# A change to a kernel

A Trainium2 kernel in Tile for eight cores. Each change is traced through the code before it is run; then its result is given, and at the end why.

## The inputs

From the reference program:

~~~python
kernel_name = 'mk_seq_postln_d1_jaxref_r8_5b0756'
~~~

The reference program's inputs, by name, type and shape, before any split over the cores:

~~~text
L0_attn_x: bfloat16 [32, 256, 128]
L0_attn_W_kv_down: bfloat16 [128, 128]
L0_attn_W_k_up: bfloat16 [128, 128]
L0_attn_W_v_up: bfloat16 [128, 128]
L0_attn_W_q: bfloat16 [128, 128]
L0_attn_W_q_rope: bfloat16 [128, 32]
L0_attn_W_k_rope: bfloat16 [128, 32]
L0_attn_W_o: bfloat16 [128, 128]
L0_ffn_Wg: bfloat16 [128, 8]
L0_ffn_Wu: bfloat16 [8, 128, 256]
L0_ffn_Wd: bfloat16 [8, 256, 128]
L0_ffn_W1: bfloat16 [128, 256]
L0_ffn_W2: bfloat16 [256, 128]
~~~

## The kernel

This version passes the check below.

~~~python
import math
from contextlib import ExitStack
import ml_dtypes
import numpy as np
import concourse.bass as bass
from concourse import mybir
AF = mybir.ActivationFunctionType
ALU = mybir.AluOpType
AX = mybir.AxisListType
BF = mybir.dt.bfloat16
F32 = mybir.dt.float32
I32 = mybir.dt.int32
ET = mybir.EngineType
PSUM = bass.MemoryType.PSUM
NB = 4
T = 256
D = 128
NH = 16
HD = 8
DR = 32
SCALE = 1.0 / math.sqrt(HD + DR)
EPS = 1e-5
def input_shard_spec():
    return {"L0_attn_x": (("core_a", "core_b", "hbm"), None, None)}
def _consts():
    inv = 1.0 / 10000.0 ** (np.arange(0, DR, 2, dtype=np.float32) / DR)
    fr = np.outer(np.arange(T, dtype=np.float32), inv).astype(np.float32)
    cos, sin = np.cos(fr).T, np.sin(fr).T
    tab = np.concatenate([cos, cos, -sin, sin] * 2, axis=0).astype(np.float32)
    p = np.arange(128)
    maskc = np.stack([((p % 64 >= 32) | ((p % 64) // 8 == j)) for j in range(4)], 1).astype(np.float32)
    f32 = np.concatenate([tab, maskc], axis=1)
    sel = np.zeros((128, 2, 128), np.float32)
    for r in range(2):
        for m in range(32):
            for h in range(2):
                sel[64 * h + m, h, 64 * r + 32 + m] = sel[64 * h + 32 + m, h, 64 * r + 32 + m] = 1
    sel = sel.reshape(128, 256)
    return f32, sel.astype(ml_dtypes.bfloat16)
def kernel(tc, ins, outs):
    nc = tc.nc
    out = outs[0]
    x = ins["L0_attn_x"]
    V, A, PE, G, SP = nc.vector, nc.scalar, nc.tensor, nc.gpsimd, nc.sync
    cf_np, sel_np = _consts()
    cf_d = nc.inline_tensor(cf_np, name="cf32")
    sel_d = nc.inline_tensor(sel_np, name="selbf")
    dsc = nc.dram_tensor("cwscratch", [NB, 16, 128], BF)
    with ExitStack() as es:
        sb = es.enter_context(tc.tile_pool(name="sb", bufs=1))
        wk = es.enter_context(tc.tile_pool(name="wk", bufs=2))
        pS = es.enter_context(tc.tile_pool(name="pS", bufs=2, space=PSUM))
        pO = es.enter_context(tc.tile_pool(name="pO", bufs=2, space=PSUM))
        pM = es.enter_context(tc.tile_pool(name="pM", bufs=2, space=PSUM))
        ev = sb.tile([128, NB, 8, 2 * D], BF, name="ev")
        with tc.manual_schedule(), ExitStack() as cs:
            _body(nc, tc, ins, out, x, V, A, PE, G, SP, cf_d, sel_d, dsc, sb, wk, pS, pO, pM, ev, cs)
def _body(nc, tc, ins, out, x, V, A, PE, G, SP, cf_d, sel_d, dsc, sb, wk, pS, pO, pM, ev, cs):
    def mtile(name):
        return pM.tile([128, 512], F32, name=name, tag="m")
    def mbf(name):
        return pM.tile([128, 1024], BF, name=name, tag="m")
    kD = nc.dram_tensor("fbk", [NB, 2, 2, 4, HD, T], BF)
    krD = nc.dram_tensor("fbkr", [NB, DR, T], BF)
    qD = nc.dram_tensor("fbq", [NB, 2, 2, 4, HD, T], BF)
    qrD = nc.dram_tensor("fbr", [NB, DR, T], BF)
    vD = nc.dram_tensor("fbv", [NB, NH, T, HD], BF)
    xn = sb.tile([128, NB, 2, D], BF, name="xn")
    xs = sb.tile([128, NB, 2, D], BF, name="xs")
    xv = x.rearrange("b (p s) d -> p b s d", s=2)
    xnv = x.rearrange("b (s p) d -> p b s d", s=2)
    idt = sb.tile([128, 128], BF, name="idt")
    sel = sb.tile([128, 256], BF, name="sel")
    avg = sb.tile([128, 128], BF, name="avg")
    cf = sb.tile([128, 260], F32, name="cf")
    wkd = sb.tile([128, 128], BF, name="wkd")
    wkr = sb.tile([128, 160], BF, name="wkr")
    wvu = sb.tile([128, 128], BF, name="wvu")
    wq = sb.tile([128, 128], BF, name="wq")
    wqr = sb.tile([128, 32], BF, name="wqr")
    wo = sb.tile([128, 128], BF, name="wo")
    wgb = sb.tile([128, 8], BF, name="wgb")
    wu = sb.tile([128, 9, 256], BF, name="wu")
    wd = sb.tile([128, 9, 2, 128], BF, name="wd")
    wqE = sb.tile([128, 2, 2, 64], BF, name="wqE")
    wkE = sb.tile([128, 2, 2, 64], BF, name="wkE")
    wt = sb.tile([128, 128], BF, name="wt")
    wv = sb.tile([128, 128], BF, name="wv")
    epsb = sb.tile([128, 1], F32, name="epsb")
    vaug = sb.tile([128, 8, NH, 9], BF, name="vaug")
    pwm = sb.tile([128, 2], F32, name="pwm")
    pwn = sb.tile([128, 1], F32, name="pwn")
    pwe = sb.tile([128, 16], F32, name="pwe")
    warm = sb.tile([128, 512], BF, name="warm")
    xT = sb.tile([128, NB, T], BF, name="xT")
    kT = sb.tile([128, NB, 2, T], BF, name="kT")
    qm = sb.tile([128, NB, 2, 4, T], BF, name="qm")
    at = sb.tile([128, NB, 2, NH, HD], BF, name="at")
    aT = sb.tile([128, NB, T], BF, name="aT")
    z = sb.tile([128, NB, 2, D], BF, name="z")
    zT = sb.tile([128, NB, T], BF, name="zT")
    cwb = sb.tile([128, NB, 8, 2, 128], BF, name="cwb")
    cwa = sb.tile([128, NB, 8, 2], BF, name="cwa")
    wg4 = sb.tile([128, 4, 8], BF, name="wg4")
    tr = sb.tile([128, NB, T], BF, name="tr")
    rcp = sb.tile([128, NB, 2, NH], F32, name="rcp")
    badi = sb.tile([1, NB], I32, name="badi")
    onec = sb.tile([128, 1], BF, name="onec")
    cw3 = sb.tile([128, 2, 8], BF, name="cw3")
    yo = sb.tile([128, NB, 2, D], BF, name="yo")
    tab, maskc = cf[:, 0:256], cf[:, 256:260]
    idb = idt[:]
    SP.dma_start(out=xn[:, 0], in_=xnv[:, 0])
    A.dma_start(out=wkr[:, 0:128], in_=ins["L0_attn_W_k_up"][:, :])
    G.memset(idt[:], 0.0)
    G.affine_select(idt[:], idt[:], pattern=[[-1, 128]], compare_op=ALU.not_equal, fill=1.0, base=0, channel_multiplier=1)
    V.memset(warm[:], 0.0)
    V.memset(wqE[:], 0.0)
    V.memset(wkE[:], 0.0)
    SP.dma_start(out=wkd[:], in_=ins["L0_attn_W_kv_down"][:, :])
    A.dma_start(out=wkr[:, 128:160], in_=ins["L0_attn_W_k_rope"][:, :])
    G.dma_start(out=wvu[:], in_=ins["L0_attn_W_v_up"][:, :])
    SP.dma_start(out=wq[:], in_=ins["L0_attn_W_q"][:, :])
    A.dma_start(out=wqr[:], in_=ins["L0_attn_W_q_rope"][:, :])
    G.dma_start(out=sel[:], in_=sel_d[:, :])
    SP.dma_start(out=cf[:], in_=cf_d[:, :])
    A.preload_act_table_set("natural_log_exp_and_others")
    SP.dma_start_transpose(out=xT[:, 1:4].rearrange("d b t -> d (b t)"), in_=x[1:4].rearrange("b t d -> (b t) d"))
    SP.dma_start(out=wo[:], in_=ins["L0_attn_W_o"][:, :])
    SP.dma_start(out=wgb[:], in_=ins["L0_ffn_Wg"][:, :])
    SP.dma_start(out=xs[:], in_=xv)
    for b in range(NB):
        G.memset(vaug[:, 2 * b : 2 * b + 2, :, 8:9], 1.0)
    G.memset(onec[:], 1.0)
    G.memset(avg[:], 1.0 / 128)
    G.memset(pwm[:], -0.5)
    G.memset(pwn[:], -1.0)
    G.memset(pwe[:], math.e)
    V.memset(epsb[:], EPS)
    def dummy(n, k=512):
        dmy = mtile("dmy")
        for _ in range(n):
            PE.matmul(dmy[:, 0:k], warm[:, 0:128], warm[:, 0:k], start=True, stop=True)
    dummy(6)
    def xpose(b):
        px = mbf("px")
        for s in range(2):
            PE.transpose(px[:, s * 128 : s * 128 + 128], xn[:, b, s, :], idb)
        V.tensor_copy(xT[:, b, :], px[:, 0:256])
    def gate_setup():
        pt = mbf("pt")
        PE.transpose(pt[:, 0:128], wo[:], idb)
        woT = sb.tile([128, 128], BF, name="woT")
        V.tensor_copy(woT[:], pt[:, 0:128])
        pg = mtile("pg")
        PE.matmul(pg[:, 0:8], avg[:], wgb[:], start=True, stop=True)
        wgc = sb.tile([128, 8], F32, name="wgc")
        V.tensor_tensor(wgc[:], wgb[:], pg[:, 0:8], op=ALU.subtract)
        V.tensor_copy(wg4[:, 0], wgc[:])
        V.tensor_tensor(wg4[:, 1], wgc[:], wg4[:, 0], op=ALU.subtract)
        return woT
    def gate_setup2(woT):
        pw = mtile("pw")
        PE.matmul(pw[:, 0:8], woT[:], wg4[:, 0], start=True, stop=False)
        PE.matmul(pw[:, 0:8], woT[:], wg4[:, 1], start=False, stop=True)
        V.tensor_copy(wg4[:, 2], pw[:, 0:8])
        V.tensor_tensor(wg4[:, 3], pw[:, 0:8], wg4[:, 2], op=ALU.subtract)
    def proj_t(b):
        ptt = mtile("ptt")
        PE.matmul(ptt[:, 0:256], wt[:], xT[:, b, :], start=True, stop=True)
        V.tensor_tensor(tr[:, b], ptt[:, 0:256], tab, op=ALU.mult)
    qts = {}
    def proj_q(b, g):
        pq = mtile("pq")
        if g == 0:
            qts[b] = wk.tile([128, 2, T], BF, name="qT")
        PE.matmul(pq[:, 0:256], wqE[:, g].rearrange("p r c -> p (r c)"), xT[:, b, :], start=True, stop=False)
        PE.matmul(pq[:, 0:256], sel[:, 0:128], tr[:, b], start=False, stop=True)
        V.tensor_copy(qts[b][:, g], pq[:, 0:256])
    def proj_k(b, g):
        pk = mtile("pk")
        PE.matmul(pk[:, 0:256], wkE[:, g].rearrange("p r c -> p (r c)"), xT[:, b, :], start=True, stop=False)
        PE.matmul(pk[:, 0:256], sel[:, 128:256], tr[:, b], start=False, stop=True)
        V.tensor_copy(kT[:, b, g], pk[:, 0:256])
    def qmask(b, js=(0, 1, 2, 3)):
        for j in js:
            V.tensor_scalar(qm[:, b, :, j, :], qts[b][:], maskc[:, j : j + 1], None, op0=ALU.mult)
    def proj_v(b):
        pv = mtile("pv")
        for qt in range(2):
            PE.matmul(pv[:, qt * 128 : qt * 128 + 128], xT[:, b, qt * 128 : qt * 128 + 128], wv[:], start=True, stop=True)
        E = V.tensor_copy if b == 0 else A.copy
        E(vaug[:, 2 * b : 2 * b + 2, :, 0:8], pv[:, 0:256].rearrange("p (n h d) -> p n h d", n=2, h=NH))
    STEPS = [(b, g, kt, jp) for b in range(NB) for g in range(2) for (kt, jp) in ((0, 0), (0, 1), (1, 0))]
    prs = {}
    pos = {0: pO.tile([128, 512], F32, name="po", tag="o")}
    started = set()
    def scores(i):
        b, g, kt, jp = STEPS[i]
        s = pS.tile([128, 2, 512], F32, name="s")
        for r in range(2):
            rs = slice(64 * r, 64 * r + 64)
            rhs = qm[rs, b, g, 2 * jp : 2 * jp + 2, :] if kt == 0 else qm[rs, b, g, :, 128:256]
            PE.matmul(s[:, r, :], kT[rs, b, g, kt * 128 : kt * 128 + 128], rhs, start=True, stop=True, tile_position=(64 * r, 0))
        pr = wk.tile([128, 2, 512], BF, name="pr", bufs=6)
        A.activation(pr[:], s[:], AF.Exp, scale=SCALE)
        if kt == 0:
            dv = pr[:].rearrange("p r (j q) -> p (r j) q", q=256)[:, :, 0:128]
        else:
            dv = pr[:].rearrange("p r (j q) -> p (r j) q", q=128)
        n = 4 if kt == 0 else 8
        G.affine_select(dv, dv, pattern=[[0, n], [1, 128]], compare_op=ALU.is_ge, fill=0.0, base=0, channel_multiplier=-1)
        prs[i] = pr
    def pv_mm(i):
        b, g, kt, jp = STEPS[i]
        pr = prs.pop(i)
        first = i % 6 == 0
        if first:
            started.add(b)
        if first and b > 0:
            pos[b] = pO.tile([128, 512], F32, name="po", tag="o")
        po = pos[b][:, 0:288].rearrange("p (a h c) -> p a h c", a=2, h=NH)
        for r in range(2):
            for jj in range(2 if kt == 0 else 4):
                h = 8 * g + 4 * r + (2 * jp + jj if kt == 0 else jj)
                if kt == 0:
                    for qt in (1, 0):
                        c = jj * 256 + qt * 128
                        PE.matmul(po[:, qt, h, :], pr[:, r, c : c + 128], vaug[:, 2 * b, h, :], start=first, stop=(qt == 0), skip_group_check=True)
                        first = False
                else:
                    PE.matmul(po[:, 1, h, :], pr[:, r, jj * 128 : jj * 128 + 128], vaug[:, 2 * b + 1, h, :], start=False, stop=True, skip_group_check=True)
        if i % 6 == 5:
            rc = rcp[:, b].unsqueeze(3)
            V.reciprocal(rc, po[:, :, :, 8:9])
            V.tensor_tensor(at[:, b], po[:, :, :, 0:8], rc.to_broadcast([128, 2, NH, HD]), op=ALU.mult)
    cks = {}
    def check_a(b, n):
        rv = rcp[:, b : b + n].rearrange("p b a h -> p (b a h)")
        g1 = wk.tile([128, 32 * n], F32, name=f"g1_{n}")
        g2 = wk.tile([128, 32 * n], BF, name=f"g2_{n}")
        V.tensor_scalar(g1[:], rv, 1e-18, None, op0=ALU.is_gt)
        V.scalar_tensor_tensor(g2[:], rv, 1e18, g1[:], op0=ALU.is_lt, op1=ALU.mult)
        cks[b] = g2
    def check_b(b, n):
        pb = mtile("pb")
        PE.matmul(pb[0:1, 0 : 32 * n], onec[:], cks[b][:], start=True, stop=True)
        gs = wk.tile([1, 1], F32, name="gs")
        V.tensor_reduce(gs[:], pb[0:1, 0 : 32 * n], axis=AX.X, op=ALU.min)
        V.tensor_scalar(badi[:, b : b + 1], gs[:], 127.5, None, op0=ALU.is_lt)
    def guard(b, n):
        bad = nc.values_load(badi[:, b : b + 1], engines=[ET.Pool], min_val=0, max_val=1)
        for bb in range(b, b + n):
            with tc.If(bad != 0):
                exact_attention(bb)
    def exact_attention(b):
        def ft(shape, name, dt=F32):
            return wk.tile(shape, dt, name=name, bufs=1)
        for r in range(2):
            G.dma_start(out=kD[b, :, r].rearrange("g j m t -> (j m) g t"), in_=kT[64 * r : 64 * r + 32, b])
        G.dma_start(out=krD[b], in_=kT[32:64, b, 0])
        G.dma_start(out=qrD[b], in_=qm[32:64, b, 0, 0, :])
        for r in range(2):
            for j in range(4):
                row = 64 * r + 8 * j
                G.dma_start(out=qD[b, :, r, j].rearrange("g m t -> m g t"), in_=qm[row : row + 8, b, :, j, :])
        for a in range(2):
            G.dma_start(out=vD[b][:, a * 128 : a * 128 + 128, :].rearrange("h p d -> p h d"), in_=vaug[:, 2 * b + a, :, 0:8])
        kv = ft([128, 32 * T], "x_kv", BF)
        tmp = ft([128, 16 * T], "x_tmp")
        sc = ft([128, 16 * T], "x_sc")
        m = ft([128, 16 * T], "x_m")
        qr = ft([128, 2, DR], "x_qr", BF)
        q8 = ft([128, 2, NH, HD], "x_q8", BF)
        srope = ft([128, 2, T], "x_srope")
        for a in range(2):
            qs = slice(a * 128, a * 128 + 128)
            G.dma_start(out=qr[:, a, :], in_=qrD[b, :, qs].rearrange("m p -> p m"))
            for h in range(0, NH, 4):
                src = qD[b, h // 8, (h // 4) % 2, :, :, qs].rearrange("j m p -> p (j m)")
                G.dma_start(out=q8[:, a, h : h + 4, :].rearrange("p j m -> p (j m)"), in_=src)
        kr = kv[:].rearrange("p (c k) -> p c k", k=T)
        G.dma_start(out=kr, in_=krD[b].unsqueeze(0).to_broadcast([128, DR, T]))
        t16 = tmp[:].rearrange("p (c k) -> p c k", k=T)
        s16 = sc[:].rearrange("p (c k) -> p c k", k=T)
        m16 = m[:].rearrange("p (c k) -> p c k", k=T)
        for a in range(2):
            for c, o in ((0, t16), (16, s16)):
                G.tensor_tensor(o, kr[:, c : c + 16], qr[:, a, c : c + 16].unsqueeze(2).to_broadcast([128, 16, T]), op=ALU.mult)
            G.tensor_tensor(t16, t16, s16, op=ALU.add)
            for st in (8, 4, 2):
                G.tensor_tensor(t16[:, 0:st], t16[:, 0:st], t16[:, st : 2 * st], op=ALU.add)
            G.tensor_tensor(srope[:, a], t16[:, 0], t16[:, 1], op=ALU.add)
        def halves(t, st):
            return t[:, :, 0:st], t[:, :, st : 2 * st]
        s4, m4, t4 = (u[:].rearrange("p (a h k) -> p a h k", a=2, h=8) for u in (sc, m, tmp))
        k8 = kv[:].rearrange("p (h d k) -> p h d k", h=8, d=4)
        v8 = kv[:].rearrange("p (h k d) -> p h d k", h=8, d=8)
        for g in range(2):
            for d in range(HD):
                if d % 4 == 0:
                    for r in range(2):
                        src = kD[b, g, r, :, d : d + 4, :].rearrange("j d k -> j (d k)")
                        dst = kv[:, 16 * r * T : 16 * (r + 1) * T].rearrange("p (j w) -> p j w", j=4)
                        G.dma_start(out=dst, in_=src.unsqueeze(0).to_broadcast([128, 4, 4 * T]))
                for a in range(2):
                    o = s4 if d == 0 else t4
                    q = q8[:, a, 8 * g : 8 * g + 8, d : d + 1].to_broadcast([128, 8, T])
                    G.tensor_tensor(o[:, a], k8[:, :, d % 4], q, op=ALU.mult)
                G.tensor_tensor(sc[:], sc[:], srope[:].unsqueeze(2).to_broadcast([128, 2, 8, T]) if d == 0 else tmp[:], op=ALU.add)
            G.tensor_copy(m16[:, :, 0:1], s16[:, :, 0:1])
            G.tensor_tensor(s16, s16, m16[:, :, 0:1].to_broadcast([128, 16, T]), op=ALU.subtract)
            G.affine_select(s4, s4, pattern=[[128, 2], [0, 8], [-1, T]], compare_op=ALU.is_ge, fill=0.0, base=0, channel_multiplier=1)
            G.tensor_copy(m[:], sc[:])
            st = T // 2
            while st:
                lo, hi = halves(m16, st)
                G.tensor_tensor(hi, hi, lo, op=ALU.subtract)
                G.tensor_scalar(hi, hi, 0.0, None, op0=ALU.max)
                G.tensor_tensor(lo, lo, hi, op=ALU.add)
                st //= 2
            G.tensor_tensor(s16, s16, m16[:, :, 0:1].to_broadcast([128, 16, T]), op=ALU.subtract)
            G.tensor_scalar(sc[:], sc[:], SCALE, None, op0=ALU.mult)
            G.tensor_tensor(sc[:], pwe[:, 0:1].to_broadcast([128, 16 * T]), sc[:], op=ALU.pow)
            G.affine_select(s4, s4, pattern=[[128, 2], [0, 8], [-1, T]], compare_op=ALU.is_ge, fill=0.0, base=0, channel_multiplier=1)
            lo, hi = halves(s16, T // 2)
            G.tensor_tensor(halves(m16, T // 2)[0], lo, hi, op=ALU.add)
            st = T // 4
            while st:
                lo, hi = halves(m16, st)
                G.tensor_tensor(lo, lo, hi, op=ALU.add)
                st //= 2
            G.tensor_tensor(m16[:, :, 0:1], m16[:, :, 0:1], pwn[:].unsqueeze(2).to_broadcast([128, 16, 1]), op=ALU.pow)
            G.tensor_tensor(s16, s16, m16[:, :, 0:1].to_broadcast([128, 16, T]), op=ALU.mult)
            tv, mv = (u[:].rearrange("p (h d k) -> p h d k", h=8, d=8) for u in (tmp, m))
            tr8 = tmp[:].rearrange("p (c k) -> p c k", c=64)
            for a in range(2):
                for c in range(0, T, 64):
                    if c % 128 == 0:
                        G.dma_start(out=kv[:].rearrange("p (h w) -> p h w", h=8), in_=vD[b, 8 * g : 8 * g + 8, c : c + 128].rearrange("h k d -> h (k d)").unsqueeze(0).to_broadcast([128, 8, 128 * HD]))
                    w = s4[:, a, :, c : c + 64].unsqueeze(2).to_broadcast([128, 8, 8, 64])
                    G.tensor_tensor(mv if c else tv, v8[:, :, :, c % 128 : c % 128 + 64], w, op=ALU.mult)
                    if c:
                        G.tensor_tensor(tmp[:], tmp[:], m[:], op=ALU.add)
                st = 32
                while st:
                    lo, hi = halves(tr8, st)
                    G.tensor_tensor(lo, lo, hi, op=ALU.add)
                    st //= 2
                G.tensor_copy(at[:, b, a, 8 * g : 8 * g + 8, :].rearrange("p h d -> p (h d)"), tr8[:, :, 0])
    def fin1(b):
        pa = mbf("pa")
        for qt in range(2):
            PE.transpose(pa[:, qt * 128 : qt * 128 + 128], at[:, b, qt].rearrange("p h d -> p (h d)"), idb)
        if b < 2:
            V.tensor_copy(aT[:, b], pa[:, 0:256])
        else:
            A.copy(aT[:, b], pa[:, 0:256])
    fst = {}
    nds = {}
    def fin2a(b):
        pw = mtile("pw")
        av = aT[:, b].rearrange("h (p s) -> h s p", s=2)
        xTv = xT[:, b].rearrange("h (p s) -> h s p", s=2)
        for s in range(2):
            PE.matmul(pw[:, s * 128 : s * 128 + 128], av[:, s, :], wo[:], start=True, stop=True)
        for s in range(2):
            lg = pw[:, 256 + s * 8 : 264 + s * 8]
            PE.matmul(lg, xTv[:, s, :], wg4[:, 0], start=True, stop=False)
            PE.matmul(lg, xTv[:, s, :], wg4[:, 1], start=False, stop=False)
            PE.matmul(lg, av[:, s, :], wg4[:, 2], start=False, stop=False)
            PE.matmul(lg, av[:, s, :], wg4[:, 3], start=False, stop=True)
        lg = pw[:, 256:272].rearrange("p (s e) -> p s e", s=2)
        u = wk.tile([128, 2, D], F32, name="u")
        V.tensor_tensor(u[:], pw[:, 0:256].rearrange("p (s d) -> p s d", s=2), xs[:, b], op=ALU.add)
        st = wk.tile([128, 2, 6], F32, name="st")
        mv = wk.tile([128, 2, 2], F32, name="mv")
        for s in range(2):
            V.bn_stats(st[:, s], u[:, s])
        mx = wk.tile([128, 2, 8], F32, name="mx")
        for s in range(2):
            V.max(mx[:, s], lg[:, s])
        for s in range(2):
            V.bn_aggr(mv[:, s], st[:, s])
        dl = wk.tile([128, 2, 8], F32, name="dl")
        mk = wk.tile([128, 2, 8], F32, name="mk")
        if b < 1:
            V.tensor_tensor(dl[:], lg, mx[:, :, 0:1].to_broadcast([128, 2, 8]), op=ALU.subtract)
        else:
            V.tensor_tensor(dl[:], lg, mx[:, :, 0:1].to_broadcast([128, 2, 8]), op=ALU.is_ge)
            nd = wk.tile([128, 2, 1], F32, name="nd")
            V.tensor_tensor(nd[:], mx[:, :, 0:1], mx[:, :, 1:2], op=ALU.subtract)
            nds[b] = nd
        V.tensor_tensor(mk[:], lg, mx[:, :, 1:2].to_broadcast([128, 2, 8]), op=ALU.is_ge)
        fst[b] = [u, mv, dl, mk]
    def fin2b(b):
        u, mv, dl, mk = fst[b]
        rs = wk.tile([128, 2, 1], F32, name="rs")
        if b < 2:
            A.activation(rs[:], mv[:, :, 1:2], AF.Ln, bias=epsb[:])
            A.activation(rs[:], rs[:], AF.Exp, scale=-0.5)
        else:
            V.tensor_scalar(rs[:], mv[:, :, 1:2], EPS, None, op0=ALU.add)
            G.tensor_tensor(rs[:], rs[:], pwm[:].unsqueeze(2), op=ALU.pow)
        fst[b].append(rs)
    def fin2c(b):
        u, mv, dl, mk, rs = fst[b]
        if b < 1:
            V.tensor_tensor(dl[:], dl[:], rs[:].to_broadcast([128, 2, 8]), op=ALU.mult)
        else:
            V.tensor_tensor(nds[b][:], nds[b][:], rs[:], op=ALU.mult)
        for s in range(2):
            V.tensor_scalar(z[:, b, s], u[:, s], mv[:, s, 0:1], rs[:, s, 0:1], op0=ALU.subtract, op1=ALU.mult)
        ex = wk.tile([128, 2, 8], F32, name="ex")
        fst[b].append(ex)
    def fin2d(b):
        u, mv, dl, mk, rs, ex = fst[b]
        if b < 1:
            A.activation(ex[:], dl[:], AF.Exp)
        else:
            nd = nds[b]
            w2 = wk.tile([128, 2, 1], F32, name="w2")
            A.activation(nd[:], nd[:], AF.Tanh, scale=0.5)
            V.tensor_tensor(ex[:], dl[:], nd[:].to_broadcast([128, 2, 8]), op=ALU.mult)
            V.tensor_scalar(w2[:], nd[:], -0.5, 0.5, op0=ALU.mult, op1=ALU.add)
            for s in range(2):
                V.scalar_tensor_tensor(cw3[:, s] if b == 3 else cwa[:, b, :, s], mk[:, s], w2[:, s], ex[:, s], op0=ALU.mult, op1=ALU.add)
            return
        V.tensor_tensor(ex[:], ex[:], mk[:], op=ALU.mult)
        sm = wk.tile([128, 2], F32, name="sm")
        V.reduce_sum(sm[:], ex[:], axis=AX.X)
        V.reciprocal(sm[:], sm[:])
        V.tensor_tensor(cwa[:, b].rearrange("p e s -> p s e"), ex[:], sm[:].unsqueeze(2).to_broadcast([128, 2, 8]), op=ALU.mult)
    def fin3(b):
        pz = mbf("pz")
        for s in range(2):
            PE.transpose(pz[:, s * 128 : s * 128 + 128], z[:, b, s], idb)
        if b < 2:
            V.tensor_copy(zT[:, b], pz[:, 0:256])
        else:
            A.copy(zT[:, b], pz[:, 0:256])
    def cw3b(k):
        return cwb[:, 3].rearrange("q e s p -> q (e s p)")[:, k * 512 : k * 512 + 512].rearrange("q (e p) -> q e p", e=4)
    def fin4(b):
        pc = mbf("pc")
        PE.transpose(pc[0:16, 0:128], cw3[:].rearrange("p s e -> p (s e)") if b == 3 else cwa[:, b].rearrange("p e s -> p (e s)"), idb)
        cwT = wk.tile([16, 128], BF, name="cwT")
        V.tensor_copy(cwT[:], pc[0:16, 0:128])
        if b == 3:
            SP.dma_start(out=dsc[b], in_=cwT[:])
            for k in range(4):
                SP.dma_start(out=cw3b(k).rearrange("q e p -> q (e p)"), in_=dsc[b, 4 * k : 4 * k + 4].flatten().unsqueeze(0).to_broadcast([128, 512]))
            return
        SP.dma_start(out=dsc[b], in_=cwT[:])
        SP.dma_start(out=cwb[:, b].rearrange("q e s p -> q (e s p)"), in_=dsc[b].flatten().unsqueeze(0).to_broadcast([128, 2048]))
    UNITS = [("ex", 0, e) for e in (0, 2, 4)] + [("sh", 0, 0), ("ex", 0, 6)] + [("ex", 1, e) for e in (0, 2, 4, 6)]
    UNITS += [("ex", 2, 0), ("ex", 2, 2), ("ex", 2, 4), ("ex", 2, 6), ("sh", 1, 0)]
    UNITS += [("hf", s, e) for s in range(2) for e in (0, 4)]
    POOL_UNITS = (4, 6)
    hts = {}
    pys = {}
    def up(i):
        kind, a, e = UNITS[i]
        pu = pS.tile([128, 2, 512], F32, name="s")
        h = wk.tile([128, 2, 512], BF, name="h", bufs=6)
        if kind == "sh":
            for ft in range(2):
                PE.matmul(pu[:, ft, :], wu[:, 8, ft * 128 : ft * 128 + 128], zT[:, 2 * a : 2 * a + 2, :], start=True, stop=True)
        elif kind == "ex":
            for k in range(2):
                for ft in range(2):
                    PE.matmul(pu[:, k, ft * 256 : ft * 256 + 256], wu[:, e + k, ft * 128 : ft * 128 + 128], zT[:, a, :], start=True, stop=True)
        else:
            for k in range(4):
                for ft in range(2):
                    c = (k % 2) * 256 + ft * 128
                    PE.matmul(pu[:, k // 2, c : c + 128], wu[:, e + k, ft * 128 : ft * 128 + 128], zT[:, 3, a * 128 : a * 128 + 128], start=True, stop=True)
        A.activation(h[:], pu[:], AF.Gelu)
        hts[i] = h
    def scale(i):
        kind, a, e = UNITS[i]
        h = hts[i]
        if kind == "sh":
            return
        h2 = wk.tile([128, 2, 512], BF, name="h2", bufs=6)
        if kind == "ex":
            E = G if i in POOL_UNITS else V
            E.tensor_tensor(
                h2[:].rearrange("f k (a t) -> f k a t", a=2),
                h[:].rearrange("f k (a t) -> f k a t", a=2),
                cwb[:, a, e : e + 2].rearrange("f k s p -> f k (s p)").unsqueeze(2).to_broadcast([128, 2, 2, 256]),
                op=ALU.mult,
            )
        else:
            V.tensor_tensor(
                h2[:].rearrange("f k2 (k a t) -> f (k2 k) a t", a=2, k=2),
                h[:].rearrange("f k2 (k a t) -> f (k2 k) a t", a=2, k=2),
                cw3b(2 * a + e // 4).unsqueeze(2).to_broadcast([128, 4, 2, 128]),
                op=ALU.mult,
            )
        hts[i] = h2
    def get_py(b):
        if b in pys:
            return False
        pys[b] = pO.tile([128, 512], F32, name="po", tag="o")
        return True
    def down(i):
        kind, a, e = UNITS[i]
        h = hts.pop(i)
        if kind == "sh":
            for b in (2 * a, 2 * a + 1):
                first = get_py(b)
                for ft in range(2):
                    for s in range(2):
                        c = (b % 2) * 256 + s * 128
                        PE.matmul(pys[b][:, s * 128 : s * 128 + 128], h[:, ft, c : c + 128], wd[:, 8, ft, :], start=first, stop=False, skip_group_check=True)
                        first = False
        elif kind == "ex":
            first = get_py(a)
            for k in range(2):
                for ft in range(2):
                    for s in range(2):
                        c = ft * 256 + s * 128
                        PE.matmul(pys[a][:, s * 128 : s * 128 + 128], h[:, k, c : c + 128], wd[:, e + k, ft, :], start=first, stop=(e + k == 7 and ft == 1), skip_group_check=True)
                        first = False
        else:
            for k in range(4):
                for ft in range(2):
                    c = (k % 2) * 256 + ft * 128
                    PE.matmul(pys[3][:, a * 128 : a * 128 + 128], h[:, k // 2, c : c + 128], wd[:, e + k, ft, :], start=False, stop=(e + k == 7 and ft == 1), skip_group_check=True)
    fns = {}
    ccx = []
    def finish_a(b, ss, act):
        n = len(ss)
        s0 = ss[0]
        u2 = wk.tile([128, n, D], F32, name=f"u2_{n}")
        st = wk.tile([128, n, 6], F32, name=f"st_{n}")
        mv = wk.tile([128, n, 2], F32, name=f"mv_{n}")
        V.tensor_tensor(u2[:], pys[b][:, s0 * 128 : (s0 + n) * 128].rearrange("p (s d) -> p s d", s=n), z[:, b, s0 : s0 + n], op=ALU.add)
        for s in range(n):
            V.bn_stats(st[:, s], u2[:, s])
        for s in range(n):
            V.bn_aggr(mv[:, s], st[:, s])
        rs = wk.tile([128, n, 1], F32, name=f"rs_{n}")
        if act:
            A.activation(rs[:], mv[:, :, 1:2], AF.Ln, bias=epsb[:])
            A.activation(rs[:], rs[:], AF.Exp, scale=-0.5)
        else:
            V.tensor_scalar(rs[:], mv[:, :, 1:2], EPS, None, op0=ALU.add)
            G.tensor_tensor(rs[:], rs[:], pwm[:, 0:n].unsqueeze(2), op=ALU.pow)
        fns[b, s0] = (u2, mv, rs)
    def finish_b(b, ss, sem):
        n = len(ss)
        s0 = ss[0]
        u2, mv, rs = fns[b, s0]
        E = G if b < 2 else V
        for s in range(n):
            E.tensor_scalar(yo[:, b, s0 + s], u2[:, s], mv[:, s, 0:1], rs[:, s, 0:1], op0=ALU.subtract, op1=ALU.mult)
        if n == 2:
            evv = ev[:, b]
        else:
            evv = ev[:, b].rearrange("p r c -> p (r c)")[:, s0 * 1024 : s0 * 1024 + 1024].rearrange("p (r c) -> p r c", r=8)
        inc = ccx[0].remote_dma_broadcast_einops(
            evv, yo[:, b, s0 : s0 + n].rearrange("p s d -> p (s d)"), remote_sem=ccx[0].sems[sem], repeat="R p c -> S p R c"
        )
        ov = out.rearrange("(r b) (p s) d -> p b r s d", b=NB, s=2)[:, b, :, s0 : s0 + n, :]
        def store(split):
            ccx[0].wait_inc(ccx[0].sems[sem], inc, acquire=[evv])
            src = evv.rearrange("p r (s d) -> p r s d", s=n)
            if split:
                SP.dma_start(out=ov[:, 0:4], in_=src[:, 0:4])
                A.dma_start(out=ov[:, 4:8], in_=src[:, 4:8])
            else:
                SP.dma_start(out=ov, in_=src)
        return store
    def keep_warm(n, k=224):
        for _ in range(n):
            b = max(pos)
            PE.matmul(pos[b][:, 288 : 288 + k], warm[:, 0:128], warm[:, 0:k], start=b not in started, stop=True, skip_group_check=True)
    xpose(0)
    ptk = mbf("ptk")
    PE.transpose(ptk[:, 0:128], wkd[:], idb)
    wkdT = sb.tile([128, 128], BF, name="wkdT")
    V.tensor_copy(wkdT[:], ptk[:, 0:128])
    dummy(7, 128)
    V.tensor_copy(wt[:, 0:32], wqr[:])
    V.tensor_copy(wt[:, 32:48], wqr[:, 16:32])
    V.tensor_copy(wt[:, 48:64], wqr[:, 0:16])
    pf = mtile("pf")
    PE.matmul(pf[:, 0:160], wkdT[:], wkr[:], start=True, stop=True)
    V.tensor_copy(wt[:, 64:96], pf[:, 128:160])
    V.tensor_copy(wt[:, 96:112], pf[:, 144:160])
    V.tensor_copy(wt[:, 112:128], pf[:, 128:144])
    A.copy(wkE[:, :, :, 0:32], pf[:, 0:128].rearrange("p (g r c) -> p g r c", g=2, r=2))
    V.tensor_copy(wqE[:, :, :, 0:32], wq[:].rearrange("p (g r c) -> p g r c", g=2, r=2))
    dummy(5, 128)
    proj_t(0)
    pk = pS.tile([128, 2, 512], F32, name="s")
    pq0 = pM.tile([128, 512], F32, name="pq0", tag="m")
    pq1 = pM.tile([128, 512], F32, name="pq1", tag="m")
    pqs = (pq0, pq1)
    for g in range(2):
        PE.matmul(pk[:, g, 0:256], wkE[:, g].rearrange("p r c -> p (r c)"), xT[:, 0, :], start=True, stop=False)
        PE.matmul(pqs[g][:, 0:256], wqE[:, g].rearrange("p r c -> p (r c)"), xT[:, 0, :], start=True, stop=False)
    for g in range(2):
        PE.matmul(pk[:, g, 0:256], sel[:, 128:256], tr[:, 0], start=False, stop=True)
        PE.matmul(pqs[g][:, 0:256], sel[:, 0:128], tr[:, 0], start=False, stop=True)
    A.copy(kT[:, 0, 0, :], pk[:, 0, 0:256])
    for j in range(4):
        V.tensor_scalar(qm[:, 0, 0, j, :], pq0[:, 0:256], maskc[:, j : j + 1], None, op0=ALU.mult)
    A.copy(kT[:, 0, 1, :], pk[:, 1, 0:256])
    keep_warm(5)
    scores(0)
    pfv = pO.tile([128, 512], F32, name="po", tag="o")
    PE.matmul(pfv[:, 0:128], wkdT[:], wvu[:], start=True, stop=True)
    keep_warm(4)
    scores(1)
    V.tensor_copy(wv[:], pfv[:, 0:128])
    qt0 = wk.tile([128, T], BF, name="qt0")
    V.tensor_copy(qt0[:], pq1[:, 0:256])
    for j in range(4):
        V.tensor_scalar(qm[:, 0, 1, j, :], qt0[:], maskc[:, j : j + 1], None, op0=ALU.mult)
    SP.dma_start(out=wu[:, 8, :], in_=ins["L0_ffn_W1"][:, :])
    SP.dma_start(out=wd[:, 8], in_=ins["L0_ffn_W2"].rearrange("(a f) d -> f a d", f=128))
    SP.dma_start(out=wu[:, 0:8, :], in_=ins["L0_ffn_Wu"].rearrange("e d f -> d e f"))
    SP.dma_start(out=wd[:, 0:8], in_=ins["L0_ffn_Wd"].rearrange("e (a f) d -> f e a d", f=128))
    gsx = {}
    def open_cc():
        ccx.append(cs.enter_context(tc.collective(replica_groups=[list(range(8))], shared_outs=[ev[:]], sems=NB + 1)))
    def do_g1():
        gsx[0] = gate_setup()
    def do_g2():
        gate_setup2(gsx[0])
    bg = {}
    def add(i, f, *a):
        bg.setdefault(i, []).append((f, a))
    add(1, proj_t, 1)
    add(1, proj_v, 0)
    add(2, proj_q, 1, 0)
    add(2, proj_q, 1, 1)
    add(3, proj_k, 1, 0)
    add(3, qmask, 1, (0, 1))
    add(4, proj_k, 1, 1)
    add(4, qmask, 1, (2, 3))
    add(5, proj_v, 1)
    add(5, proj_t, 2)
    add(5, do_g1)
    add(6, proj_q, 2, 0)
    add(6, do_g2)
    add(7, proj_q, 2, 1)
    add(9, proj_k, 2, 0)
    add(9, qmask, 2, (0, 1))
    add(10, proj_k, 2, 1)
    add(10, qmask, 2, (2, 3))
    add(8, check_a, 0, 1)
    add(9, check_b, 0, 1)
    add(10, guard, 0, 1)
    add(11, proj_v, 2)
    add(11, proj_t, 3)
    add(12, proj_q, 3, 0)
    add(13, proj_q, 3, 1)
    add(13, qmask, 3, (0, 1))
    add(14, check_a, 1, 1)
    add(15, proj_k, 3, 0)
    add(15, qmask, 3, (2, 3))
    add(15, check_b, 1, 1)
    add(16, guard, 1, 1)
    add(16, proj_k, 3, 1)
    add(30, open_cc)
    add(17, fin1, 0)
    add(17, proj_v, 3)
    add(18, fin2a, 0)
    add(19, fin2b, 0)
    add(19, fin2c, 0)
    add(20, fin2d, 0)
    add(20, check_a, 2, 1)
    add(21, fin3, 0)
    add(21, fin1, 1)
    add(22, fin4, 0)
    add(22, check_b, 2, 1)
    add(22, fin2a, 1)
    add(23, guard, 2, 1)
    add(23, fin2b, 1)
    add(23, fin2c, 1)
    add(24, fin2d, 1)
    add(25, fin3, 1)
    add(25, fin1, 2)
    add(26, check_a, 3, 1)
    add(26, fin4, 1)
    add(26, fin2a, 2)
    add(27, check_b, 3, 1)
    add(27, fin2b, 2)
    add(28, guard, 3, 1)
    add(28, fin2c, 2)
    add(29, fin2d, 2)
    add(30, fin3, 2)
    add(30, fin1, 3)
    add(31, fin4, 2)
    add(31, fin2a, 3)
    add(32, fin2b, 3)
    add(33, fin2c, 3)
    add(34, fin2d, 3)
    add(35, fin3, 3)
    add(35, fin4, 3)
    NS = len(STEPS)
    NU = len(UNITS)
    LAG, SLAG, MLAG = 3, 2, 4
    WARM = [2, 1, 0, 1, 1, 1] + [1, 1, 2, 1, 1, 1] + [1, 1, 2, 1, 1, 2] + [1, 2, 2, 2, 1, 2]
    stores = {}
    def do_send(i, b, ss, sem):
        stores[i + 3] = finish_b(b, ss, sem)
    for i in range(NS + NU + MLAG):
        if i < NS:
            if i > 1:
                scores(i)
        elif i - NS < NU:
            up(i - NS)
            if i - NS == NU - 1:
                A.preload_act_table_set("natural_log_exp_and_others")
        u = i - NS - SLAG
        if 0 <= u < NU:
            scale(u)
        if i < NS and i % 6 == 2:
            keep_warm(WARM[i])
        if 0 <= i - LAG < NS:
            pv_mm(i - LAG)
        if 1 < i < NS and i % 6 != 2:
            keep_warm(WARM[i])
        for f, a in bg.pop(i, []):
            f(*a)
        u = i - NS - MLAG
        if u >= 0:
            down(u)
            kind, a, e = UNITS[u]
            fb = 2 if kind == "sh" and a == 1 else a if kind == "ex" and e == 6 and a < 2 else None
            if fb is not None:
                finish_a(fb, [0, 1], False)
                add(i + 1, do_send, i + 1, fb, [0, 1], fb)
            if kind == "hf" and e == 4:
                finish_a(3, [a], a == 1)
                if a == 0:
                    add(i + 1, do_send, i + 1, 3, [0], 3)
                else:
                    do_send(i + 1, 3, [1], 4)
        if i in stores:
            stores.pop(i)(False)
    for k in sorted(stores):
        stores[k](k == max(stores))
    assert not bg
~~~

## The check

Each version is built for the chip and then run in the instruction-level simulator with its race detector on. The run must end, and the outputs must be finite and agree with the reference within bounds. A version can fail by a data race, a semaphore race, a deadlock, NaN or inf, wrong values, a read of memory that it has not written, or a refusal by the build. The simulator fills memory that was never written with NaN and refuses most reads of bytes that still belong to an earlier tile. Tile gives a tile its slot at its first write; tiles of one tag take their slots in the order in which the code first writes them, while other ready work may be reordered; a deadlock over slots is found when the kernel is built.

## Change 1, to the kernel above

~~~diff
--- before.py
+++ after.py
@@ -4,6 +4,8 @@
 import numpy as np
 import concourse.bass as bass
 from concourse import mybir
+from concourse.libnrt import TRN2_NUM_CORES_PER_NODE as NODE
+from concourse.libnrt import PhysicalAddress, get_dma_mask_from_physical, logical_to_physical_core_id
 AF = mybir.ActivationFunctionType
 ALU = mybir.AluOpType
 AX = mybir.AxisListType
@@ -549,6 +551,17 @@
             V.tensor_scalar(rs[:], mv[:, :, 1:2], EPS, None, op0=ALU.add)
             G.tensor_tensor(rs[:], rs[:], pwm[:, 0:n].unsqueeze(2), op=ALU.pow)
         fns[b, s0] = (u2, mv, rs)
+    def send_root(dst, src, sem):
+        cc = ccx[0]
+        for arm in tc.SwitchCoreId([ET.Pool], n=256):
+            rank = arm.logical % 8
+            root = logical_to_physical_core_id(arm.logical % NODE - rank, arm.node_id_4, trn_type="TRN2")
+            pa = PhysicalAddress.from_phys(root, node_id=arm.node_id_4)
+            free = get_dma_mask_from_physical(arm.pa.phys, root)
+            mask = sum(1 << e for e in [e for e in range(16) if free >> e & 1][:8])
+            cc.remote_dma(dst[:, rank], src, remote_sem=cc.sems[sem], pid=pa.pnc, routing_id=pa.rid, dma_engine_mask=mask)
+            if rank == 0:
+                cc.wait_inc(cc.sems[sem], 64, acquire=[dst])
     def finish_b(b, ss, sem):
         n = len(ss)
         s0 = ss[0]
@@ -560,12 +573,9 @@
             evv = ev[:, b]
         else:
             evv = ev[:, b].rearrange("p r c -> p (r c)")[:, s0 * 1024 : s0 * 1024 + 1024].rearrange("p (r c) -> p r c", r=8)
-        inc = ccx[0].remote_dma_broadcast_einops(
-            evv, yo[:, b, s0 : s0 + n].rearrange("p s d -> p (s d)"), remote_sem=ccx[0].sems[sem], repeat="R p c -> S p R c"
-        )
+        send_root(evv, yo[:, b, s0 : s0 + n].rearrange("p s d -> p (s d)"), sem)
         ov = out.rearrange("(r b) (p s) d -> p b r s d", b=NB, s=2)[:, b, :, s0 : s0 + n, :]
         def store(split):
-            ccx[0].wait_inc(ccx[0].sems[sem], inc, acquire=[evv])
             src = evv.rearrange("p r (s d) -> p r s d", s=n)
             if split:
                 SP.dma_start(out=ov[:, 0:4], in_=src[:, 0:4])
~~~

### Trace

1. The diff, hunk by hunk.
 - Imports: `NODE`, `PhysicalAddress`, `get_dma_mask_from_physical`, `logical_to_physical_core_id`. No buffer is touched.
 - `send_root(dst, src, sem)` is new: a Pool `SwitchCoreId` with 256 arms, one `cc.remote_dma` per arm into `dst[:, rank]`, and a `wait_inc` of 64 on `cc.sems[sem]` only in arms with `rank == 0`. It touches `ev`, `yo` and semaphores 0 to 4.
 - `finish_b`: the call `remote_dma_broadcast_einops(evv, ...)` becomes `send_root(evv, ...)`; `inc` disappears.
 - `store`: the line `ccx[0].wait_inc(ccx[0].sems[sem], inc, acquire=[evv])` is removed; both forms of the store from `evv` remain.

2. Names and shapes. `arm.logical` runs over 0 to 255, so `rank` is 0 to 7. For logical 0, root index is 0; for logical 77, rank is 5 and 77 % 128 - 5 = 72; for logical 255, rank is 7 and 127 - 7 = 120. Each is the first core of its group of eight.
 For a two-column send `dst` is `ev[:, b]`, shape [128, 8, 256], so `dst[:, rank]` is [128, 256]; `src` is [128, 2*128] = [128, 256]. For batch 3, s0 = 0, `evv` is columns 0 to 1023 viewed as [128, 8, 128] and `src` is [128, 128]; for s0 = 1, columns 1024 to 2047. Shapes agree and the two halves are disjoint. All operands are bf16 in SBUF, which a DMA may reach.

3. Could the semaphore count be wrong at the root? The mask takes the first eight set bits of `free`. If each selected engine posts one increment, eight senders give 8 * 8 = 64, equal to the waited value. The Trainium skill states that an ordinary local DMA counts to 16 with the issuer filling the remainder; it does not say how a masked remote DMA counts. The printed lines do not give the size of `free` either. The constant 64 is consistent with one increment per chosen engine, so no fault follows from the printed lines.

4. Can different increments meet one wait? Sends use semaphore 0 for batch 0, 1 for batch 1, 2 for batch 2, 3 for the first half of batch 3 and 4 for the second. Each has one send per core and one wait. `sems=NB + 1` gives five. If 64 is the full sum, the wait is met only by all eight arrivals.

5. Can the root's wait hang Pool? In the old form the wait came at the store, three trips later for batches 0 to 2 and after the loop for batch 3; now it follows the send in the same arm. At the root, Pool stops until seven peers have sent the same batch. A peer's arm has no `wait_inc`, so a peer's send does not wait for the other cores' sends. `open_cc` runs in trip 30 on all cores, before the first send. The first send comes after unit 4 or later, well past trip 30. Other Pool work at the root, such as `scale` for unit 6 or the `pow` of `finish_a`, is delayed, but no peer waits for it. No cycle appears.

6. Is the source complete and kept? `yo[:, b, s0 + s]` is written by Pool for b < 2 and by VectorE otherwise, then read by the remote DMA; the dependency runs through the tile. Each slice of `yo` is written once, so no overwrite races the send.

7. Is the root's store ordered after arrivals? The arm carries `acquire=[dst]` with `dst` being `evv`, and the SP store reads `evv` later. The acquire stands on Pool and makes the tile's newest access, so the later store is ordered behind the switch. The removed wait is thereby replaced on rank 0. The last store also issues half from ScalarE; it reads the same tile and is ordered likewise.

8. Who writes `ev` on ranks 1 to 7? Search the lines: `ev` is allocated in `kernel`, named in `shared_outs=[ev[:]]`, viewed in `finish_b`, and written only by the send. The old broadcast, with pattern `"R p c -> S p R c"`, wrote every receiver's slot for every sender. The new call names a single destination, `pid=pa.pnc, routing_id=pa.rid` of the root. Rank 5's arm writes slot 5 in rank 0's `ev` and nothing in its own. No peer sends to rank 5 either. No memset of `ev` exists.

9. Does rank 5 skip the store? `store` has no branch on the core: `SP.dma_start(out=ov, in_=src)` runs everywhere, and `ov` covers all r from 0 to 7. First store: batch 0, [128, 8, 256] from `ev[:, 0]`, never written on rank 5. Middle: batch 2, the same. Last: batch 3's second half in two DMAs, the same. Each reads SBUF that holds the simulator's NaN fill and puts it into `out`. Those bytes belong to no earlier tile, since `ev` is a pool tile with one allocation, so no refusal for stale ownership is due; the values simply travel as NaN.

10. Is only rank 0's `out` compared? No printed line restricts the outputs: `input_shard_spec` speaks of the input alone, and `ov` on each core spans the whole result. If the comparison took rank 0 alone, the gathered data there would be complete by steps 2 to 7. That deciding line is not printed.

11. Weighing. The root's path closes, apart from the increment count. On ranks 1 to 7 the store of never-written `ev` is certain on every schedule and fills their outputs with NaN. The forecast is failure by NaN in an output, seen when outputs are checked; the remaining chance of passing rests on only the root's output being examined.

Verdict before the run: it produces NaN or inf (chance of passing: 33 in 100).

### Result

The version read memory that it had not written, or went out of bounds.

~~~text
concourse.bass_interp.WorkerFailure: Worker process crashed during simulation: 2 (exit code 1), 6 (exit code 1), 7 (exit code 1), 8 (exit code 1)
Worker 2 raised RuntimeError: Attempt to read data for sbuf tensor ev_109 (id: 6) accessed memory that's uninitialized
(The other workers' errors are in this exception's `raised`, and on stderr.)
~~~

## Trying a fix

Steps 8 and 9 found the fault, but the simulator refused the read itself: Worker 2 stops on `ev_109`, uninitialized; workers 6, 7 and 8 also exit. A repair can fill `ev` on ranks 1 to 7 before `store`; forwarding from the root keeps the gather.

~~~diff
--- before.py
+++ after.py
@@ -563,4 +563,12 @@
             if rank == 0:
                 cc.wait_inc(cc.sems[sem], 64, acquire=[dst])
+                for peer in range(1, 8):
+                    far = logical_to_physical_core_id(arm.logical % NODE + peer, arm.node_id_4, trn_type="TRN2")
+                    pa = PhysicalAddress.from_phys(far, node_id=arm.node_id_4)
+                    free = get_dma_mask_from_physical(arm.pa.phys, far)
+                    mask = sum(1 << e for e in [e for e in range(16) if free >> e & 1][:8])
+                    cc.remote_dma(dst, dst, remote_sem=cc.sems[sem], pid=pa.pnc, routing_id=pa.rid, dma_engine_mask=mask)
+            else:
+                cc.wait_inc(cc.sems[sem], 8, acquire=[dst])
     def finish_b(b, ss, sem):
         n = len(ss)
~~~

The root forwards all eight slots after its 64 arrivals, and each peer's store waits for the forwarded write. Peers send before depending on the root, so no cycle arises. New risks are the count of 8 per masked DMA, which no printed line proves, the differing totals 64 and 8 at the join, and a remote write whose source and destination name the same shared view. These leave moderate confidence. Chance of passing: 56 in 100.

The patched version passed the check.

The run shows in the simulator that the store on ranks 1 to 7 no longer reads unwritten bytes of `ev` and that the counts 64 and 8 are met; the patched version was not run on a chip. The patch cures the fault and keeps the gather at the root. Its cost is that each forward reads `dst`, so the root's Pool must wait for all arrivals before it issues one, and that it adds seven sends per block. No other place needs mending.

## Why change 1 failed

In the check, a DMA may read only SBUF bytes of its core that the core or a peer has written; the store's DMA is such a read. The rule comes from the message and the stated check. Before the change, the broadcast gave all eight cores' `ev` a writer for every slot. On a chip (not run) the unpatched store would copy leftover SBUF bytes into `out` on ranks 1 to 7, while the root's gather would be untouched.

The trace in hindsight. The trace's cause was right, the form of failure was not. Step 8 decided it. Step 9's "the values simply travel as NaN" is false, as is step 11's "fills their outputs with NaN": the read itself was refused. Step 5's "Pool stops until seven peers have sent" is false for change 1: `wait_inc` executes nothing and holds no engine; later accesses of `ev` wait. Its "`scale` for unit 6" is not delayed either: it issues in trip 24 + 2 + 6 = 32, the first send in 33. The `pow` of a later `finish_a` does not touch `ev`, so the announced count does not delay it. Step 7 credits the arm's place on Pool; in fact an access after the join waits for the largest count announced in any arm, 64. On the root the arrivals must supply it. On ranks 1 to 7 of the failing version the join pads the count up to it, so their store is released with nothing received. In the patched version those ranks announce 8 and the join pads the rest. Its pass bears out, in the simulator, step 3's guessed count of 64; it leaves step 10's doubt open, because every core now stores the full gather. Step 11's "the remaining chance of passing rests on only the root's output being examined" is false: the refused read ends the run whichever outputs are compared.

To carry over. When a broadcast is replaced by a send to one root, check that every core which still reads the gather buffer has a writer for the bytes it reads; here a store without a rank test read unwritten memory on the cores other than the root.
